# A change to a kernel

A Trainium2 kernel in raw Bass. Each change is traced through the code before it is run; then its result is given, and at the end why.

## The inputs

The reference program's inputs, by name, type and shape:

~~~text
x: float32 [2048, 256]
adj: float32 [2048, 2048]
L0_gnn_Wq: float32 [256, 2048]
L0_gnn_Wk: float32 [256, 2048]
L0_gnn_Wv: float32 [256, 2048]
L0_gnn_Wout: float32 [2048, 256]
L1_gnn_W1: float32 [256, 64]
L1_gnn_W2: float32 [64, 64]
L1_gnn_W3: float32 [256, 64]
L1_gnn_U1: float32 [2, 256, 256]
L1_gnn_U2: float32 [2, 256, 256]
L1_gnn_U3: float32 [2, 256, 256]
L1_gnn_gamma: float32 [256]
L1_gnn_beta: float32 [256]
L2_gnn_W: float32 [256, 256]
L2_gnn_b: float32 [256]
L3_gnn_weight: float32 [256, 256]
~~~

## The kernel

This version passes the check below. Parts that the changes do not touch are left out, as marked.

~~~python
from contextlib import ExitStack
import concourse.bass as bass
from concourse import mybir
F32 = mybir.dt.float32
F16 = mybir.dt.float16
BF16 = mybir.dt.bfloat16
I32 = mybir.dt.int32
U32 = mybir.dt.uint32
ALU = mybir.AluOpType
ACT = mybir.ActivationFunctionType
X = mybir.AxisListType.X
ABSMAX = bass.bass_isa.ReduceOp.absmax
ds = bass.ds
P = 128
N, D, HEADS = 2048, 256, 8
T = N // P
KC = D // P
CH = N // (N // HEADS)
ROWS = N // HEADS
BANK = 512
# ... lines 21 to 23 left out
P_SCALE = 32768.0
VW_SCALE = 2.0 ** -7
LN_EPS = 1e-5
LO_GAIN = 2048.0
DEG_SCALE = 0.25
A_SCALE = 64.0
X_SCALE = 1024.0
# ... lines 31 to 38 left out
class Chain:
    def __init__(self, engine, sem, base=0):
        self.engine, self.sem, self.base, self.n = engine, sem, base, 0
# ... lines 42 to 44 left out
    def wait(self):
        self.engine.wait_ge(self.sem, self.base + self.n)
    def note(self, ins):
        self.n += 1
        ins.then_inc(self.sem, 1)
# ... lines 50 to 62 left out
def build(nc, a, out):
    g = ExitStack()
    def sb(stack, name, shape, dt=F32):
        return stack.enter_context(nc.sbuf_tensor(name, shape, dt))
    def ps(stack, name, shape, dt=F32):
        return stack.enter_context(nc.psum_tensor(name, shape, dt))
    with g:
        def phase(run, *args, **kwargs):
            own = []
            def sem(name):
                own.append(nc.alloc_semaphore(name))
                return own[-1]
            run(nc, sb, ps, sem, *args, **kwargs)
            nc.clear_and_free_semaphores(own)
            nc.all_engine_barrier()
        bias_d = nc.dram_tensor("bias_scratch", (T, P, BW), F32, kind="Internal").ap()
        at_d = nc.dram_tensor("adjT_scratch", (T, P, 2 * N), F16, kind="Internal").ap()
        x_d = nc.dram_tensor("x_scratch", (P, T, D), F32, kind="Internal").ap()
        acc = sb(g, "acc", [P, T, D])
        ident = sb(g, "ident", [P, P])
        am = sb(g, "am", [P, 4])
        winv = sb(g, "winv", [P, 4])
        sc = sb(g, "sc", [P, 8])
        halfp = sb(g, "halfp", [P, T])
        deg = sb(g, "deg", [P, 2, T])
        with ExitStack() as c:
            WH = [sb(c, f"w{n}_hi", [P, KC, N], F16) for n in "qkv"]
            WL = [sb(c, f"w{n}_lo", [P, KC, N], F16) for n in "qkv"]
            hT_hi = sb(c, "hT_hi", [P, KC, N], F16)
            hT_lo = sb(c, "hT_lo", [P, KC, N], F16)
            phase(setup, a, bias_d, acc, ident, am, winv, sc, halfp, WH, WL, hT_hi, hT_lo)
            phase(adjacency, a["adj"], bias_d, at_d, sc, ident, deg)
            phase(attend, a["L0_gnn_Wout"], bias_d, acc, ident, winv, sc, WH, WL, hT_hi, hT_lo)
# ... lines 96 to 108 stand in the diff
                QT, KT = sb(c1, "logit_q", [P, N]), sb(c1, "logit_k", [P, N])
                for step in range(2):
                    X_ = (Y, XA)[step]
                    phase(refresh, f"qk{step}", acc if step == 0 else XA, X_, ident, halfp, norm=(step == 0),
                          logits=(w1, w2, w3, QT, KT), parts=Xp, rows=X_SCALE)
                    phase(nucleus, f"nuc{step}", QT, KT, Xp, XA, ident,
# ... lines 115 to 132 stand in the diff
    x_loaded, rest_loaded = sem("x_loaded"), sem("rest_loaded")
    dve, pool = sem("setup_dve"), sem("setup_pool")
    extremes, largest, powers, w_hi, stats_done = sem("extremes"), sem("largest"), sem("powers"), sem("w_hi"), sem("stats_done")
    rstd_done, centred, rectified, h_tp, h_hi, h_lo = (sem(s) for s in ("rstd_done", "centred", "rectified", "h_tp", "h_hi", "h_lo"))
    ident_made = sem("ident_made")
    with ExitStack() as c:
        stage = [sb(c, f"w_stage{n}", [P, KC, N]) for n in range(3)]
        hx = sb(c, "hx", [P, T, D])
        stats, mv = sb(c, "stats", [P, T, 6]), sb(c, "mv", [P, T, 2])
        rstd = sb(c, "rstd", [P, T])
        ext = sb(c, "ext", [P, 8])
        wo = acc
        tp = [ps(c, f"h_tp{n}", [P, BANK]) for n in range(2)]
        block = nc.Block()
        with block:
            @block.sync
            def _(sp):
                sp.dma_start(hx[:, :, :], a["x"].rearrange("(t p) d -> p t d", p=P)).then_inc(x_loaded, 16)
                for n, w in enumerate(("Wq", "Wk", "Wv")):
                    sp.dma_start(stage[n][:, :, :], a["L0_gnn_" + w].rearrange("(k p) n -> p k n", p=P)).then_inc(w_loaded[n], 16)
                sp.dma_start(wo[:, :, :], a["L0_gnn_Wout"].rearrange("(t p) d -> p t d", p=P)).then_inc(w_loaded[3], 16)
                sp.wait_ge(extremes, 1)
                for q in range(2):
                    sp.dma_start(acc[:, :, :].rearrange("p (c q) d -> p c q d", q=2)[:, :, q, :],
                                 nodes(a["x"])[:, :, q, :]).then_inc(rest_loaded, 16)
                sp.wait_ge(rest_loaded, 32)
            @block.gpsimd
            def _(pl):
                nc.gpsimd.memset(ident[:, :], 0.0).then_inc(pool, 1)
                pl.wait_ge(pool, 1)
                nc.gpsimd.affine_select(out=ident[:, :], in_=ident[:, :], compare_op=ALU.not_equal, fill=1.0, base=0,
                                        pattern=[[-1, P]], channel_multiplier=1).then_inc(ident_made, 1)
                nc.gpsimd.memset(halfp[:, :], -0.5).then_inc(pool, 1)
                pl.wait_ge(stats_done, 1)
                nc.gpsimd.tensor_scalar(rstd[:, :], mv[:, :, 1], LN_EPS, None, ALU.add).then_inc(pool, 1)
                pl.wait_ge(pool, 3)
                nc.gpsimd.tensor_tensor(rstd[:, :], rstd[:, :], halfp[:, :], ALU.pow).then_inc(rstd_done, 1)
                pl.wait_ge(extremes, 1)
                nc.gpsimd.partition_all_reduce(am[:, :], ext[:, 0:4], P, ABSMAX).then_inc(largest, 1)
# ... lines 172 to 208 left out
            def _(s):
                for t in range(T):
                    s.wait_ge(centred, t + 1)
                    nc.scalar.activation(hx[:, t, :], hx[:, t, :], ACT.Relu, scale=H_SCALE).then_inc(rectified, 1)
                s.wait_ge(powers, 1)
                for n in range(3):
                    nc.scalar.activation(WH[n][:, :, :], stage[n][:, :, :], ACT.Copy, scale=winv[:, n:n + 1]).then_inc(w_hi, 1)
                for b in range(2 * T // 4):
                    k, t0 = b % KC, b // KC * BANK
                    s.wait_ge(h_tp, b + 1)
                    nc.scalar.activation(hT_hi[:, k, t0:t0 + BANK], tp[b % 2][:, :], ACT.Copy).then_inc(h_hi, 1)
            @block.tensor
            def _(pe):
                pe.wait_ge(ident_made, 1)
                pe.wait_ge(rectified, T)
                for b in range(2 * T // 4):
                    k, t0 = b % KC, b // KC * 4
                    if b >= 2:
                        pe.wait_ge(h_lo, b - 1)
                    for t in range(4):
                        last = nc.tensor.transpose(tp[b % 2][:, t * P:(t + 1) * P], hx[:, t0 + t, k * P:(k + 1) * P], ident[:, :])
                    last.then_inc(h_tp, 1)
def adjacency(nc, sb, ps, sem, adj, bias_d, at_d, sc, ident, deg):
    loaded = [sem(f"adj_loaded{q}") for q in range(2)]
    (doubled, zeroed, made, dve, tposed, hi_done, lo_done, summed) = (
        sem("adj_" + s) for s in ("doubled", "zeroed", "made", "dve", "tposed", "hi", "lo", "summed"))
    stored = [sem(f"bias_stored{q}") for q in range(2)]
    at_stored = [sem(f"at_stored{q}") for q in range(2)]
    rows = adj.rearrange("(q p c) m -> c q p m", q=2, p=P, c=CH)
    with ExitStack() as c:
        A = [sb(c, f"adj_rows{q}", [P, N]) for q in range(2)]
        W = [sb(c, f"adj_twice{q}", [P, N]) for q in range(2)]
# ... lines 241 to 243 left out
        AT = [sb(c, f"adjT{q}", [P, 2, T, P], F16) for q in range(2)]
        col = sb(c, "col_parts", [P, T, T])
        twice = sb(c, "row_twice", [P, T])
        TP = [ps(c, f"adj_tp{n}", [P, BANK]) for n in range(4)]
        FREE = 2
        block = nc.Block()
        with block:
            @block.sync
            def _(sp):
                def store(i, q):
                    sp.wait_ge(made, 2 * i + q + 1 + FREE)
                    sp.dma_start(bias_d[ds(2 * i + q, 1), :, :].rearrange("a p m -> p (a m)"), B[q][:, :]).then_inc(stored[q], 16)
                    sp.wait_ge(lo_done, 8 * i + 4 * q + 4 + 4)
                    sp.dma_start(at_d[ds(2 * i + q, 1), :, :].rearrange("a p m -> p (a m)"),
                                 AT[q][:, :, :, :].rearrange("p x m n -> p (x m n)")).then_inc(at_stored[q], 16)
                for q in range(2):
                    sp.dma_start(A[q][:, :], rows[0, q, :, :]).then_inc(loaded[q], 16)
                with sp.Fori(0, CH) as i:
                    for q in range(2):
                        store(i, q)
                for q in range(2):
                    sp.wait_ge(stored[q], 16 * CH + 16)
                    sp.wait_ge(at_stored[q], 16 * CH + 16)
            @block.tensor
            def _(pe):
                with pe.Fori(0, CH) as i:
                    for q in range(2):
                        pe.wait_ge(loaded[q], 16 * i + 16)
                        rows_q = permuted(A[q][:, :])
                        for b in range(4):
                            pe.wait_ge(lo_done, 8 * i + 4 * q + b + 1)
                            for m in range(4):
                                t = 4 * b + m
                                last = nc.tensor.transpose(TP[b][:, m * P:(m + 1) * P], rows_q[:, t // 2, t % 2 * P:(t % 2 + 1) * P], ident[:, :])
                            last.then_inc(tposed, 1)
            @block.scalar
            def _(s):
                def tile(i, q):
                    s.wait_ge(loaded[q], 16 * i + 16)
                    s.wait_ge(made, 2 * i + q + 1)
                    nc.scalar.activation(W[q][:, :], A[q][:, :], ACT.Copy, scale=sc[:, 2:3],
                                         accum_out=twice[:, ds(2 * i + q, 1)]).then_inc(doubled, 1)
                    s.wait_ge(at_stored[q], 16 * i + 16)
                    for b in range(4):
                        s.wait_ge(tposed, 8 * i + 4 * q + b + 1)
                        nc.scalar.activation(AT[q][:, 0, 4 * b:4 * b + 4, :].rearrange("p a b -> p (a b)"), TP[b][:, :], ACT.Copy,
                                             scale=A_SCALE).then_inc(hi_done, 1)
                with s.Fori(0, CH - 1) as i:
                    for q in range(2):
                        tile(i, q)
                        s.wait_ge(doubled, 2 * i + q + 1)
                        s.wait_ge(zeroed, 2 * i + q + 1)
                        s.dma_start(A[q][:, :], rows[ds(i + 1, 1), q, :, :].rearrange("a p m -> p (a m)")).then_inc(loaded[q], 16)
                for q in range(2):
                    tile(CH - 1, q)
# ... lines 299 to 337 left out
def attend(nc, sb, ps, sem, wout, bias_d, acc, ident, winv, sc, WH, WL, hT_hi, hT_lo):
# ... lines 339 to 346 left out
    with ExitStack() as c:
        VT = [sb(c, f"vT_{n}", [P, KC, N], F16) for n in ("hi", "lo")]
        QT = [sb(c, f"qT_{n}", [P, KC, N], F16) for n in ("hi", "lo")]
        KT = [sb(c, f"kT_{n}", [P, KC, N], F16) for n in ("hi", "lo")]
        VW = [sb(c, f"vw_{n}", [P, T, D], F16) for n in ("hi", "lo")]
        WO = [sb(c, f"wo_{n}", [P, KC, D], F16) for n in ("hi", "lo")]
# ... lines 353 to 356 left out
        PT = [[sb(c, f"pT{q}_{n}", [P, T, P], F16) for n in ("hi", "lo")] for q in range(2)]
        small = sb(c, "att_small", [P, 2, 8])
        minus = sb(c, "minus", [P, 1])
        L = [ps(c, f"logits{n}", [P, 2 * BANK]) for n in range(2)]
        VP = [ps(c, f"vw_ps{n}", [P, BANK]) for n in range(2)]
        AV = [ps(c, f"av{n}", [P, D]) for n in range(2)]
# ... lines 363 to 370 left out
        block = nc.Block()
        with block:
# ... lines 373 to 407 left out
            def _(pe):
                def project(h, n):
                    kind = kinds[n]
                    with pe.Fori(0, 2) as u:
# ... lines 412 to 416 left out
                        for b in range(4):
# ... lines 418 to 427 left out
                            else:
                                pe.wait_ge(bank_free, KQV * h + 8 * n + 4 * u + b + 1)
                                for m in range(2):
                                    o = bank[b][:, m * ROWS:(m + 1) * ROWS]
                                    for k in range(KC):
                                        for w, x in ((0, 0), (0, 1), (1, 0)):
                                            W = (WH, WL)[w][kind[0]]
                                            hT = (hT_hi, hT_lo)[x]
                                            last = nc.tensor.matmul(o, W[:, k, ds((4 * u + b) * D + m * P, P)], hT[:, k, ds(h * ROWS, ROWS)],
                                                                    start=(k == 0 and w == x == 0), stop=(k == 1 and w == 1))
                            last.then_inc(proj, 1)
                def qk(i, t, first=None):
                    if first is not None:
                        pe.wait_ge(bank_free, KQV * (first + 1) + BANKS_FREE)
                    for half in range(2):
                        pe.wait_ge(logits_read, 2 * i + half + READS_FREE - 1)
                        for b in range(2):
                            o = L[half][:, b * BANK:(b + 1) * BANK]
                            c0 = half * 2 * BANK + b * BANK
                            for k in range(KC):
                                for w, x in ((0, 0), (0, 1), (1, 0)):
                                    last = nc.tensor.matmul(o, QT[w][:, k, ds(t * P, P)], KT[x][:, k, c0:c0 + BANK],
                                                            start=(k == 0 and w == x == 0), stop=(k == 1 and w == 1))
                        last.then_inc(scores, 1)
                def av(i, par, h):
# ... lines 453 to 456 left out
                    for m in range(T):
                        for w, x in ((0, 0), (0, 1), (1, 0)):
                            last = nc.tensor.matmul(AV[par][:, :], PT[par][w][:, m, :], VW[x][:, m, :],
# ... lines 460 to 619 left out
def prepare(nc, sb, ps, sem, a, deg, scales, ident, ident16, halfp, w1, w2, w3, gb, sc, acc, x_d):
    loaded, stored, dve, bases, powed, vec_done, spread, ratios, largest = (sem("prep_" + s) for s in (
        "loaded", "stored", "dve", "bases", "powed", "vec", "spread", "ratios", "largest"))
    with ExitStack() as c:
# ... lines 624 to 629 left out
        block = nc.Block()
        with block:
            @block.sync
            def _(sp):
                sp.dma_start(row[:, 0:D], a["L1_gnn_gamma"].rearrange("(a d) -> a d", a=1)).then_inc(loaded, 16)
                sp.dma_start(row[:, D:2 * D], a["L1_gnn_beta"].rearrange("(a d) -> a d", a=1)).then_inc(loaded, 16)
                sp.dma_start(w1[:, :, :], a["L1_gnn_W1"].rearrange("(k p) n -> p k n", p=P)).then_inc(loaded, 16)
                for n in range(2):
                    sp.dma_start(w3[:, :, n, :], a["L1_gnn_W3"].rearrange("(k p) n -> p k n", p=P)).then_inc(loaded, 16)
                    sp.dma_start(w2[:, n, :], a["L1_gnn_W2"]).then_inc(loaded, 16)
                sp.dma_start(x_d, acc[:, :, :]).then_inc(stored, 16)
                sp.wait_ge(loaded, 16 * 7)
                sp.wait_ge(stored, 16)
            @block.vector
            def _(v):
                link = Chain(v, dve)
                link(nc.vector.memset(ones[:, :], 1.0))
                link(nc.vector.tensor_scalar(ident16[:, :], ident[:, :], A_SCALE, None, ALU.mult))
                link(nc.vector.tensor_scalar(scales[:, 0:2, :], deg[:, :, :], 1.0, 1e-12, ALU.add, ALU.max))
                link(nc.vector.reciprocal(scales[:, 0:2, :], scales[:, 0:2, :]))
                link(nc.vector.scalar_tensor_tensor(out=ratio[:, :], in0=deg[:, 0, :], scalar=1.0, in1=scales[:, 1, :],
                                                    op0=ALU.add, op1=ALU.mult))
                nc.vector.tensor_reduce(top[:, 0:1], ratio[:, :], X, ALU.max).then_inc(ratios, 1)
                link(nc.vector.tensor_scalar(base[:, 0, :], deg[:, 0, :], 1e-8, None, ALU.add))
                link(nc.vector.tensor_scalar(zero[:, :], deg[:, 0, :], 1.0, 0.0, ALU.add, ALU.is_equal))
                nc.vector.scalar_tensor_tensor(out=base[:, 1, :], in0=deg[:, 0, :], scalar=1.0, in1=zero[:, :],
# ... lines 656 to 658 left out
                nc.vector.tensor_tensor(scales[:, 3, :], scales[:, 3, :], zero[:, :], ALU.mult).then_inc(vec_done, 1)
                v.wait_ge(largest, 1)
                link(nc.vector.tensor_scalar(top[:, 1:2].bitcast(U32), top[:, 1:2].bitcast(U32), 0x7F800000, None, ALU.bitwise_and))
                link(nc.vector.tensor_scalar(sc[:, 7:8], top[:, 1:2], 1.0 / X_SCALE, None, ALU.mult))
                nc.vector.reciprocal(sc[:, 6:7], sc[:, 7:8]).then_inc(vec_done, 1)
                v.wait_ge(loaded, 16 * 7)
                nc.vector.tensor_scalar(w3[:, :, :, :], w3[:, :, :, :], 0.5, None, ALU.mult).then_inc(vec_done, 1)
                v.wait_ge(spread, 1)
                nc.vector.tensor_copy(gb[:, :, :].rearrange("p a d -> p (a d)"), bc[:, :]).then_inc(vec_done, 1)
            @block.gpsimd
            def _(pl):
                pl.wait_ge(bases, 1)
                for n in range(2):
                    last = nc.gpsimd.tensor_tensor(scales[:, 2 + n, :], base[:, n, :], halfp[:, :], ALU.pow)
                last.then_inc(powed, 1)
                pl.wait_ge(ratios, 1)
                nc.gpsimd.partition_all_reduce(top[:, 1:2], top[:, 0:1], P, ABSMAX).then_inc(largest, 1)
            @block.tensor
            def _(pe):
# ... lines 678 to 684 stand in the diff
        w0, w3 = sb(c, "l2_w", [P, KC, D]), sb(c, "l3_w", [P, KC, D])
        row, ones = sb(c, "l2_b_row", [1, D]), sb(c, "l2_ones", [1, P])
        ext, top = sb(c, "l3_ext", [P, 4]), sb(c, "l3_top", [P, 4])
        tp, bc = ps(c, "l2_tp", [P, BANK]), ps(c, "l2_bc", [P, D])
        block = nc.Block()
        with block:
            @block.sync
            def _(sp):
# ... lines 693 to 698 stand in the diff
                pe.wait_ge(loaded, 48)
                pe.wait_ge(one, 1)
                for k in range(KC):
                    for o in range(KC):
                        nc.tensor.transpose(tp[:, k * D + o * P:k * D + (o + 1) * P], w0[:, o, k * P:(k + 1) * P], ident[:, :])
                nc.tensor.matmul(bc[:, :], ones[:, :], row[:, :], start=True, stop=True).then_inc(turned, 1)
            @block.gpsimd
            def _(pl):
                pl.wait_ge(extreme, 1)
                nc.gpsimd.partition_all_reduce(top[:, 0:1], ext[:, 2:3], P, ABSMAX).then_inc(largest, 1)
            @block.vector
            def _(v):
                link = Chain(v, dve)
                nc.vector.memset(ones[:, :], 1.0).then_inc(one, 1)
                link.note(nc.vector.tensor_scalar(l2_in[:, :], scales[:, 2, :], DEG_SCALE, None, ALU.mult))
                v.wait_ge(loaded, 48)
                link(nc.vector.tensor_reduce(ext[:, 0:1], w3[:, :, :], mybir.AxisListType.XY, ALU.max, apply_absolute_value=True))
                nc.vector.tensor_scalar(ext[:, 2:3], ext[:, 0:1], 1e-30, None, ALU.max).then_inc(extreme, 1)
                v.wait_ge(turned, 1)
                nc.vector.tensor_copy(wT[:, :, :].rearrange("p k d -> p (k d)"), tp[:, :]).then_inc(copied, 1)
                nc.vector.tensor_copy(bb[:, :], bc[:, :]).then_inc(copied, 1)
                v.wait_ge(largest, 1)
                link(nc.vector.tensor_scalar(top[:, 0:1].bitcast(U32), top[:, 0:1].bitcast(U32), 0x7F800000, None, ALU.bitwise_and))
                link(nc.vector.tensor_scalar(top[:, 1:2], top[:, 0:1], 1.0 / 64.0, None, ALU.mult))
                link(nc.vector.reciprocal(top[:, 2:3], top[:, 1:2]))
                link.note(nc.vector.tensor_scalar(l3_in[:, :], scales[:, 3, :], top[:, 2:3], None, ALU.mult))
                link.note(nc.vector.tensor_scalar(l3_out[:, :], scales[:, 3, :], top[:, 1:2], None, ALU.mult))
def normalize_onto(nc, sb, ps, sem, name, src, halfp, gb, add, stored):
    stats_done, rstd_done, dve, scaled, shifted, loaded, summed = (
        sem(f"{name}_{s}") for s in ("stats_done", "rstd_done", "dve", "scaled", "shifted", "loaded", "summed"))
    with ExitStack() as c:
        stats, mv, rstd = sb(c, name + "_stats", [P, T, 6]), sb(c, name + "_mv", [P, T, 2]), sb(c, name + "_rstd", [P, T])
        block = nc.Block()
        with block:
            @block.sync
            def _(sp):
                sp.dma_start(add[:, :, :], stored).then_inc(loaded, 16)
            @block.gpsimd
            def _(pl):
                pl.wait_ge(stats_done, 1)
                nc.gpsimd.tensor_tensor(rstd[:, :], rstd[:, :], halfp[:, :], ALU.pow).then_inc(rstd_done, 1)
                pl.wait_ge(loaded, 16)
                for t in range(T):
                    nc.gpsimd.tensor_tensor(add[:, t, :], add[:, t, :], gb[:, 1, :], ALU.add).then_inc(shifted, 1)
            @block.vector
            def _(v):
                link = Chain(v, dve)
                normalize_stats(nc, v, link, src, stats, mv)
                nc.vector.tensor_scalar(rstd[:, :], mv[:, :, 1], LN_EPS, None, ALU.add).then_inc(stats_done, 1)
                for t in range(T):
                    nc.vector.scalar_tensor_tensor(out=src[:, t, :], in0=src[:, t, :], scalar=mv[:, t, 0:1], in1=gb[:, 0, :],
                                                   op0=ALU.subtract, op1=ALU.mult).then_inc(scaled, 1)
                v.wait_ge(rstd_done, 1)
                v.wait_ge(scaled, T)
                for t in range(T):
                    v.wait_ge(shifted, t + 1)
                    nc.vector.scalar_tensor_tensor(out=add[:, t, :], in0=src[:, t, :], scalar=rstd[:, t:t + 1], in1=add[:, t, :],
                                                   op0=ALU.mult, op1=ALU.add).then_inc(summed, 1)
def refresh(nc, sb, ps, sem, name, src, dst, ident, halfp, norm=False, weight=None, onto=None, logits=None,
            parts=None, rows=None, bias=None, lo_gain=None):
    (stats_done, rstd_done, dve, centred, ready, tp_s, xt_s, prod_s, u_read, q_s, q_read, w_loaded, scaled, biased, w2_s, w2_read) = (
        sem(f"{name}_{s}") for s in ("stats_done", "rstd_done", "dve", "centred", "ready", "turned", "xT", "product", "u_read",
                                     "qk", "qk_read", "w_loaded", "scaled", "biased", "w2", "w2_read"))
    QUAD = 4
    QUADS = T // QUAD
    turn = weight is not None or logits is not None
    with ExitStack() as c:
# ... lines 766 to 769 left out
        if turn:
            xT = [sb(c, f"{name}_xT{n}", [P, KC, BANK]) for n in range(2)]
            TP = [[ps(c, f"{name}_tp{n}{k}", [P, BANK]) for k in range(KC)] for n in range(2)]
        if weight is not None:
            W = sb(c, name + "_w", [P, KC, D])
            U = [ps(c, f"{name}_u{n}", [P, BANK]) for n in range(2)]
        if logits is not None:
            w1, w2, w3, QT, KT = logits
            Q, K = ps(c, name + "_q", [64, BANK]), ps(c, name + "_k", [P, BANK])
            w2x, w3x = w2[:, :, :].rearrange("p a n -> p (a n)"), w3[:, :, :, :].rearrange("p k a n -> p k (a n)")
        block = nc.Block()
        with block:
            if weight is not None:
                @block.sync
                def _(sp):
                    sp.dma_start(W[:, :, :], weight.rearrange("(k p) d -> p k d", p=P)).then_inc(w_loaded, 16)
            @block.gpsimd
            def _(pl):
                if norm:
                    pl.wait_ge(stats_done, 1)
                    nc.gpsimd.tensor_tensor(rstd[:, :], rstd[:, :], halfp[:, :], ALU.pow).then_inc(rstd_done, 1)
                if bias is not None:
                    for t in range(T):
                        pl.wait_ge(centred, t + 1)
                        nc.gpsimd.tensor_tensor(bias[0][:, t, :], bias[0][:, t, :], bias[1][:, :], ALU.add).then_inc(biased, 1)
            if turn:
                @block.tensor
                def _(pe):
                    def turned(b):
                        if norm:
                            pe.wait_ge(ready, QUAD * b + QUAD)
                        if b >= 2:
                            pe.wait_ge(xt_s, KC * (b - 1))
                        for k in range(KC):
                            for m in range(QUAD):
                                last = nc.tensor.transpose(TP[b % 2][k][:, m * P:(m + 1) * P], dst[:, QUAD * b + m, k * P:(k + 1) * P], ident[:, :])
                        last.then_inc(tp_s, 1)
                    def products(b):
                        pe.wait_ge(xt_s, KC * (b + 1))
                        x = xT[b % 2]
                        if weight is not None:
                            if b:
                                pe.wait_ge(u_read, QUAD * b)
                            for m in range(QUAD):
                                for k in range(KC):
                                    last = nc.tensor.matmul(U[m // 2][:, m % 2 * D:(m % 2 + 1) * D], x[:, k, m * P:(m + 1) * P], W[:, k, :],
                                                            start=(k == 0), stop=(k == 1))
                        if logits is not None:
                            if b:
                                pe.wait_ge(q_read, 2 * b)
                            for o, w in ((Q, w1[:, :, :]), (K, w3x)):
                                for k in range(KC):
                                    last = nc.tensor.matmul(o[:, :], w[:, k, :], x[:, k, :], start=(k == 0), stop=(k == 1))
                        last.then_inc(prod_s, 1)
# ... lines 824 to 836 left out
            def _(s):
                for b in range(QUADS + 2):
# ... lines 839 to 848 left out
                    if parts and b >= 2:
                        for t in range(QUAD * (b - 2), QUAD * (b - 1)):
# ... lines 851 to 854 left out
                            nc.scalar.activation(rest[:, t, :], dst[:, t, :], ACT.Copy,
                                                 scale=rows if isinstance(rows, float) else rows[:, t:t + 1]).then_inc(scaled, 1)
            @block.vector
            def _(v):
                link = Chain(v, dve)
                def read(b):
                    v.wait_ge(prod_s, b + 1)
                    if weight is not None:
# ... lines 863 to 872 left out
                def cut(b):
                    tiles = range(QUAD * b, QUAD * b + QUAD)
                    v.wait_ge(scaled, QUAD * b + QUAD)
                    for t in tiles:
                        link.note(nc.vector.tensor_copy(parts[0][:, t, :], rest[:, t, :]))
                    link.wait()
                    for t in tiles:
                        to = parts[1] if lo_gain is None else rest
                        link.note(nc.vector.tensor_tensor(to[:, t, :], rest[:, t, :], parts[0][:, t, :], ALU.subtract))
                    if lo_gain is not None:
                        link.wait()
                        for t in tiles:
                            link.note(nc.vector.tensor_scalar(parts[1][:, t, :], rest[:, t, :], lo_gain, None, ALU.mult))
                if norm:
                    normalize_stats(nc, v, link, src, stats, mv)
                    nc.vector.tensor_scalar(rstd[:, :], mv[:, :, 1], LN_EPS, None, ALU.add).then_inc(stats_done, 1)
                    v.wait_ge(rstd_done, 1)
                    for t in range(T):
                        nc.vector.tensor_scalar(dst[:, t, :], src[:, t, :], mv[:, t, 0:1], rstd[:, t:t + 1],
                                                ALU.subtract, ALU.mult).then_inc(centred, 1)
                for b in range(QUADS):
                    if turn:
                        read(b)
                    if parts and b:
                        cut(b - 1)
                if parts:
                    cut(QUADS - 1)
                if logits is not None:
# ... lines 901 to 913 stand in the diff
        PR = [ps(c, f"{name}_pr{m}", [P, BANK]) for m in range(2)]
        TP = [ps(c, f"{name}_tp{n}", [P, BANK]) for n in range(2)]
# ... lines 916 to 943 stand in the diff
                    if weight is None:
                        return
                    pe.wait_ge(xs_s, t + 1 + FREE)
                    pe.wait_ge(u_free, t + 1)
                    for k in range(KC):
                        last = nc.tensor.transpose(TP[b][:, k * P:(k + 1) * P], xs[b][:, k * P:(k + 1) * P], ident[:, :])
                    last.then_inc(tp_s, 1)
                    pe.wait_ge(xt_s, t + 1)
# ... lines 952 to 965 stand in the diff
                def scale_rows(t, b):
                    s.wait_ge(prod, t + 1)
                    s.wait_ge(u_free, t + 1)
                    nc.scalar.activation(xs[b][:, :], PR[b][:, 0:D], ACT.Relu if weight is None else ACT.Copy,
                                         scale=rsc[:, 0, ds(t, 1)]).then_inc(xs_s if lo_gain is None else first_s, 1)
                def weighted(t, b):
                    if weight is None:
                        return
                    s.wait_ge(tp_s, t + 1)
                    nc.scalar.activation(xT[b][:, :], TP[b][:, 0:D], ACT.Copy).then_inc(xt_s, 1)
                s.wait_ge(u_free, FREE)
                scale_rows(0, 0)
                with s.Fori(0, T // 2 - 1) as j:
                    scale_rows(2 * j + 1, 1)
                    weighted(2 * j, 0)
                    scale_rows(2 * j + 2, 0)
                    weighted(2 * j + 1, 1)
# ... lines 983 to 986 left out
            def _(v):
                link = Chain(v, dve)
                link(nc.vector.tensor_scalar(rsc[:, 0, :], rows, 1.0 / (scale * A_SCALE), None, ALU.mult))
                link(nc.vector.tensor_scalar(rsc[:, 1, :], rsc[:, 0, :], 1.0 / (lo_gain or 1.0), None, ALU.mult))
                nc.vector.memset(xs[0][:, :], 0.0).then_inc(xs_s, FREE)
                v.wait_ge(xs_s, FREE)
                nc.vector.memset(xs[0][:, :], 0.0).then_inc(u_free, FREE)
                v.wait_ge(u_free, FREE)
                def here(x, t):
                    return x[:, ds(t, 1), :].rearrange("p a d -> p (a d)")
                def scaled(t, b):
                    if lo_gain is not None:
                        v.wait_ge(first_s, t + 1)
                        nc.vector.scalar_tensor_tensor(out=xs[b][:, :], in0=PR[b][:, D:2 * D], scalar=rsc[:, 1, ds(t, 1)], in1=xs[b][:, :],
                                                       op0=ALU.mult, op1=ALU.add).then_inc(xs_s, 1)
                    if weight is None:
                        v.wait_ge(xs_s, t + 1 + FREE)
                        nc.vector.tensor_tensor(here(target, t), here(target, t), xs[b][:, :], ALU.add).then_inc(u_free, 1)
                def add(t, b):
                    if weight is not None:
                        v.wait_ge(u_s, t + 1)
                        nc.vector.tensor_tensor(here(target, t), here(target, t), UP[b][:, 0:D], ALU.add).then_inc(u_free, 1)
# ... lines 1009 to 1017 left out
def nucleus(nc, sb, ps, sem, name, QT, KT, parts, out, ident, diffusion):
    weights, at_d, scales, ident16, y, sc, Xp, Xf, Xb, step = diffusion
    jobs = [(Xp, 2)] if step == 0 else [(Xf, 1), (Xb, 1)]
    (u_loaded, hi_loaded, lo_loaded, s_prod, rsc_s, xs_s, parts_s, rest_cut, s_tp, s_xt, weighted, y_s) = (
        sem(f"{name}_{s}") for s in ("u_loaded", "at_hi", "at_lo", "s_product", "row_scales", "xs", "xs_hi", "xs_lo", "xs_turned",
                                     "xs_T", "weighted", "y"))
    (scores, peaked, exped, masked_s, rs_s, tp_s, hi_s, rest_s, lo_s, prod_s, out_s, minus_made) = (
        sem(f"{name}_{s}") for s in ("scores", "peaked", "exped", "masked", "kept_inverse", "turned", "hi", "rest", "lo", "product",
                                     "out", "minus_made"))
    (asked, flagged, pchain) = (sem(f"{name}_{s}") for s in ("asked", "flagged", "pool_chain"))
    C = CUTS[step]
    LAST = T - G
    RING = (4, 1)[step]
    with ExitStack() as c:
# ... lines 1032 to 1036 left out
        PT = [sb(c, f"{name}_pT{n}", [P, T, P], F16) for n in ("hi", "lo")]
# ... lines 1038 to 1059 left out
        U = sb(c, name + "_u", [P, FACTORS, KC, D])
# ... lines 1061 to 1063 left out
        L = [ps(c, f"{name}_l{n}", [P, N]) for n in range(2)]
        TP = [L[1][:, n * BANK:(n + 1) * BANK] for n in range(2)]
        SP = L[1][:, 3 * BANK:4 * BANK]
        PR = [L[1][:, 2 * BANK:2 * BANK + D], SP[:, 0:D]]
# ... lines 1068 to 1071 left out
        block = nc.Block()
        with block:
            @block.sync
            def _(sp):
                for n, u in enumerate(weights):
                    sp.dma_start(U[:, n, :, :], u.rearrange("(k p) d -> p k d", p=P)).then_inc(u_loaded, 16)
                for t in range(T):
                    if t:
                        sp.wait_ge(s_prod, len(jobs) * t)
                    sp.dma_start(AH[:, :, :].rearrange("p m n -> p (m n)"), at_d[t, :, 0:N]).then_inc(hi_loaded, 16)
                    sp.dma_start(AL[:, :, :].rearrange("p m n -> p (m n)"), at_d[t, :, N:2 * N]).then_inc(lo_loaded, 16)
            @block.tensor
            def _(pe):
                def diffuse_tile(t):
# ... lines 1086 to 1092 left out
                    for n, (rows, _) in enumerate(jobs):
# ... lines 1094 to 1098 left out
                        for part in rows:
                            last = nc.tensor.matmul(o, ident16[:, :], part[:, t, :], start=False, stop=(part is rows[1]))
                        last.then_inc(s_prod, 1)
                    pe.wait_ge(xs_s, 2 * t + 2)
                    for r in range(2):
                        for k in range(KC):
                            last = nc.tensor.transpose(TP[0][:, r * D + k * P:r * D + (k + 1) * P], xs[:, t % RING, r, k * P:(k + 1) * P], ident[:, :])
                    for k in range(KC if FACTORS == 3 else 0):
                        last = nc.tensor.transpose(TP[1][:, k * P:(k + 1) * P], out[:, t, k * P:(k + 1) * P], ident[:, :])
# ... lines 1108 to 1116 left out
                def logits(g, k):
# ... lines 1118 to 1120 left out
                    for b in range(4):
                        last = nc.tensor.matmul(scores_in(i)[:, b * BANK:(b + 1) * BANK], QT[:, i * P:(i + 1) * P], KT[:, b * BANK:(b + 1) * BANK],
                                                start=True, stop=True)
                    last.then_inc(scores, 1)
                def multiply(g, k):
# ... lines 1126 to 1129 left out
                    def turn(q):
                        if 4 * i + q:
                            pe.wait_ge(hi_s, 4 * i + q)
                        for m in range(4):
                            last = nc.tensor.transpose(TP[0][:, m * P:(m + 1) * P], tokens(q, m), ident[:, :])
# ... lines 1135 to 1144 left out
                    def times(q):
                        pe.wait_ge(lo_s, 4 * i + q + 1)
                        for m in range(4 * q, 4 * q + 4):
                            for x, y in ((0, 0), (0, 1), (1, 0)):
                                last = nc.tensor.matmul(PR[k % 2], PT[x][:, m, :], parts[y][:, m, :],
# ... lines 1150 to 1169 left out
                def last_tiles():
                    def turn(k, q):
# ... lines 1172 to 1178 left out
                        for m in range(4):
                            last = nc.tensor.transpose(L[0][:, q * BANK + m * P:q * BANK + (m + 1) * P],
# ... lines 1181 to 1185 left out
                    for k in range(G):
                        i = LAST + k
                        pe.wait_ge(out_s, i - 1)
                        for q in range(4):
                            pe.wait_ge(lo_s, 4 * i + q + 1)
                            for m in range(4 * q, 4 * q + 4):
                                for x, y in ((0, 0), (0, 1), (1, 0)):
                                    last = nc.tensor.matmul(PR[k % 2], PT[x][:, m, :], parts[y][:, m, :],
# ... lines 1194 to 1300 left out
            def _(pl):
                link = Chain(pl, pchain)
                def spread(n):
                    pl.wait_ge(asked, n)
                    link(nc.gpsimd.partition_all_reduce(got[:, :], ask[:, :], P, ABSMAX))
                    nc.gpsimd.tensor_copy(flag[:, :], got[:, :]).then_inc(flagged, 1)
                for n in range((9, 4)[step]):
                    spread(n + 1)
# ... lines 1309 to 1681 left out
    stored = sem("out_stored")
    block = nc.Block()
    with block:
        @block.sync
        def _(sp):
            for q in range(2):
                sp.dma_start(nodes(out)[:, :, q, :], acc[:, :, :].rearrange("p (c q) d -> p c q d", q=2)[:, :, q, :]).then_inc(stored, 16)
            sp.wait_ge(stored, 32)
_INS = ["x", "adj", "L0_gnn_Wq", "L0_gnn_Wk", "L0_gnn_Wv", "L0_gnn_Wout", "L1_gnn_W1", "L1_gnn_W2", "L1_gnn_W3", "L1_gnn_U1",
        "L1_gnn_U2", "L1_gnn_U3", "L1_gnn_gamma", "L1_gnn_beta", "L2_gnn_W", "L2_gnn_b", "L3_gnn_weight"]
def kernel(**inputs):
# ... lines 1693 to 1698 left out
    for name in _INS:
        a = _np.ascontiguousarray(inputs[name])
        arrays[f"in_{name}_dram"] = a
        args[name] = nc.dram_tensor(f"in_{name}_dram", a.shape, _mybir.dt.from_np(a.dtype), kind="ExternalInput").ap()
# ... lines 1703 to 1706 left out
~~~

## The check

Each version is built for the chip and then run in the instruction-level simulator with its race detector on. The run must end, and the outputs must be finite and agree with the reference within bounds. A version can fail by a data race, a semaphore race, a deadlock, NaN or inf, wrong values, a read of memory that it has not written, or a refusal by the build. The simulator fills memory that was never written with NaN and refuses most reads of bytes that still belong to an earlier tile.

## Change 1, to the kernel above

~~~diff
--- before.py
+++ after.py
@@ -96,13 +96,13 @@
         scales = sb(g, "scales", [P, 4, T])
         ident16 = sb(g, "ident16", [P, P], BF16)
         with ExitStack() as c:
-            w1, w3 = sb(c, "w1", [P, KC, 64]), sb(c, "w3", [P, KC, 2, 64])
-            w2 = sb(c, "w2", [64, 2, 64])
             gb = sb(c, "gamma_beta", [P, 2, D])
             Y = sb(c, "y", [P, T, D])
             XA = acc
-            phase(prepare, a, deg, scales, ident, ident16, halfp, w1, w2, w3, gb, sc, acc, x_d)
             with ExitStack() as c1:
+                w1, w3 = sb(c1, "w1", [P, KC, 64]), sb(c1, "w3", [P, KC, 2, 64])
+                w2 = sb(c1, "w2", [64, 2, 64])
+                phase(prepare, a, deg, scales, ident, ident16, halfp, w1, w2, w3, gb, sc, acc, x_d)
                 Xp = [sb(c1, f"x_{n}", [P, T, D], F16) for n in ("hi", "lo")]
                 Xf = [sb(c1, f"xf_{n}", [P, T, D], F16) for n in ("hi", "lo")]
                 Xb = [sb(c1, f"xb_{n}", [P, T, D], F16) for n in ("hi", "lo")]
@@ -115,18 +115,20 @@
                           ([a["L1_gnn_U1"][step], a["L1_gnn_U2"][step]] + [a["L1_gnn_U3"][0]] * step, at_d, scales, ident16, Y, sc,
                            Xp, Xf, Xb, step))
                 phase(refresh, "u3", XA, XA, ident, halfp, weight=a["L1_gnn_U3"][1], onto=Y)
-            phase(normalize_onto, "l1out", Y, halfp, gb, acc, x_d)
-        with ExitStack() as c:
-            H = sb(c, "h", [P, T, D])
-            wT = sb(c, "l2_wT", [P, KC, D])
+            H = Y
+            AT = sb(c, "adjT", [P, T, 2, T, P], F16)
+            at_here = [nc.alloc_semaphore(f"adjT_here{t}") for t in range(T)]
+            wT = gb
             bb = sb(c, "l2_bias", [P, D])
             l2_in, l3_in, l3_out = (sb(c, n, [P, T]) for n in ("l2_in", "l3_in", "l3_out"))
             Hq = [sb(c, f"h_{n}", [P, T, D], F16) for n in ("hi", "lo")]
-            phase(last_weights, a, ident, wT, bb, scales, l2_in, l3_in, l3_out)
+            phase(normalize_onto, "l1out", Y, halfp, gb, acc, x_d)
+            phase(last_weights, a, ident, wT, bb, scales, l2_in, l3_in, l3_out, at_d, AT, at_here)
             phase(refresh, "l2h", acc, H, ident, halfp, norm=True, parts=Hq, rows=l2_in[:, :], bias=(acc, bb), lo_gain=LO_GAIN)
-            phase(diffuse, "l2d", at_d, ident, None, acc, Hq, DEG_SCALE, scales[:, 2, :], wT, LO_GAIN)
+            phase(diffuse, "l2d", AT, at_here, ident, None, acc, Hq, DEG_SCALE, scales[:, 2, :], wT, LO_GAIN)
             phase(refresh, "l3h", acc, H, ident, halfp, norm=True, weight=a["L3_gnn_weight"], parts=Hq, rows=l3_in[:, :])
-            phase(diffuse, "l3d", at_d, ident, ident16, acc, Hq, 1.0, l3_out[:, :], None, None)
+            phase(diffuse, "l3d", AT, at_here, ident, ident16, acc, Hq, 1.0, l3_out[:, :], None, None)
+            nc.clear_and_free_semaphores(at_here)
         phase(finish, acc, out)
 def setup(nc, sb, ps, sem, a, bias_d, acc, ident, am, winv, sc, halfp, WH, WL, hT_hi, hT_lo):
     w_loaded = [sem(f"{w}_loaded") for w in ("wq", "wk", "wv", "wout")]
@@ -678,7 +680,7 @@
                 pe.wait_ge(loaded, 16 * 7)
                 pe.wait_ge(dve, 1)
                 nc.tensor.matmul(bc[:, :], ones[:, :], row[:, :], start=True, stop=True).then_inc(spread, 1)
-def last_weights(nc, sb, ps, sem, a, ident, wT, bb, scales, l2_in, l3_in, l3_out):
+def last_weights(nc, sb, ps, sem, a, ident, wT, bb, scales, l2_in, l3_in, l3_out, at_d, AT, at_here):
     loaded, turned, copied, one, dve, extreme, largest = (
         sem("lastw_" + s) for s in ("loaded", "turned", "copied", "one", "dve", "extreme", "largest"))
     with ExitStack() as c:
@@ -693,6 +695,8 @@
                 sp.dma_start(w3[:, :, :], a["L3_gnn_weight"].rearrange("(k p) n -> p k n", p=P)).then_inc(loaded, 16)
                 sp.dma_start(w0[:, :, :], a["L2_gnn_W"].rearrange("(k p) n -> p k n", p=P)).then_inc(loaded, 16)
                 sp.dma_start(row[:, :], a["L2_gnn_b"].rearrange("(a d) -> a d", a=1)).then_inc(loaded, 16)
+                for t in range(T):
+                    sp.dma_start(AT[:, t, :, :, :].rearrange("p x m n -> p (x m n)"), at_d[t, :, :]).then_inc(at_here[t], 16)
                 sp.wait_ge(loaded, 48)
             @block.tensor
             def _(pe):
@@ -901,13 +905,11 @@
                     for b in range(QUADS):
                         v.wait_ge(w2_s, b + 1)
                         nc.vector.tensor_copy(QT[:, b * BANK:(b + 1) * BANK], TP[b // 2][b % 2][:, :]).then_inc(w2_read, 1)
-def diffuse(nc, sb, ps, sem, name, at_d, ident, ident16, target, parts, scale, rows, weight, lo_gain):
-    at_loaded = [sem(f"{name}_at_loaded{n}") for n in range(2)]
+def diffuse(nc, sb, ps, sem, name, AT, at_here, ident, ident16, target, parts, scale, rows, weight, lo_gain):
     prod, first_s, xs_s, tp_s, xt_s, u_s, u_free, dve = (sem(f"{name}_{s}") for s in (
         "product", "first", "scaled", "turned", "xt", "weighted", "free", "dve"))
     FREE = 2
     with ExitStack() as c:
-        AT = [sb(c, f"{name}_at{n}", [P, 2, T, P], F16) for n in range(2)]
         xs = [sb(c, f"{name}_xs{n}", [P, D]) for n in range(2)]
         xT = [sb(c, f"{name}_xT{n}", [P, D]) for n in range(2)]
         rsc = sb(c, f"{name}_row_scales", [P, 2, T])
@@ -916,28 +918,21 @@
         UP = [ps(c, f"{name}_up{n}", [P, BANK]) for n in range(2)]
         block = nc.Block()
         with block:
-            @block.sync
-            def _(sp):
-                with sp.Fori(0, T // 2) as j:
-                    for b in range(2):
-                        sp.wait_ge(xs_s, 2 * j + b + 1)
-                        sp.dma_start(AT[b][:, :, :, :].rearrange("p x m n -> p (x m n)"),
-                                     at_d[ds(2 * j + b, 1), :, :].rearrange("a p m -> p (a m)")).then_inc(at_loaded[b], 16)
             @block.tensor
             def _(pe):
-                def multiply(t, b, half):
-                    pe.wait_ge(at_loaded[b], 16 * (half + 1))
+                def multiply(t, b):
+                    pe.wait_ge(at_here[t], 16)
                     pe.wait_ge(xs_s, t + 1)
                     low_sum = 0 if lo_gain is None else 1
                     for o, pairs in enumerate([[(0, 0), (1, 0)] + [(0, 1)] * (1 - low_sum), [(0, 1)] * low_sum]):
                         for m in range(T if pairs else 0):
                             for x, y in pairs:
-                                last = nc.tensor.matmul(PR[b][:, o * D:(o + 1) * D], AT[b][:, x, m, :], parts[y][:, m, :],
+                                last = nc.tensor.matmul(PR[b][:, o * D:(o + 1) * D], AT[:, t, x, m, :], parts[y][:, m, :],
                                                         start=(m == 0 and (x, y) == pairs[0]),
                                                         stop=(ident16 is None and m == T - 1 and (x, y) == pairs[-1]))
                     if ident16 is not None:
                         for y, part in enumerate(parts):
-                            last = nc.tensor.matmul(PR[b][:, 0:D], ident16[:, :], part[:, ds(t, 1), :].rearrange("p a d -> p (a d)"),
+                            last = nc.tensor.matmul(PR[b][:, 0:D], ident16[:, :], part[:, t, :],
                                                     start=False, stop=(y == 1))
                     last.then_inc(prod, 1)
                 def weigh(t, b):
@@ -952,14 +947,10 @@
                     for k in range(KC):
                         last = nc.tensor.matmul(UP[b][:, 0:D], xT[b][:, k * P:(k + 1) * P], weight[:, k, :], start=(k == 0), stop=(k == 1))
                     last.then_inc(u_s, 1)
-                multiply(0, 0, 0)
-                with pe.Fori(0, T // 2 - 1) as j:
-                    multiply(2 * j + 1, 1, j)
-                    weigh(2 * j, 0)
-                    multiply(2 * j + 2, 0, j + 1)
-                    weigh(2 * j + 1, 1)
-                multiply(T - 1, 1, T // 2 - 1)
-                weigh(T - 2, 0)
+                multiply(0, 0)
+                for t in range(1, T):
+                    multiply(t, t % 2)
+                    weigh(t - 1, (t - 1) % 2)
                 weigh(T - 1, 1)
             @block.scalar
             def _(s):
~~~

### Trace

1. The diff, hunk by hunk.
 - Build, first part: `w1`, `w3`, `w2` and `prepare` move from scope `c` into `c1`.
 - Build, second part: `H = Y` and `wT = gb`. `AT` [P, T, 2, T, P] F16 and sixteen semaphores `at_here` are allocated in `c`, beside `bb`, `l2_in`, `l3_in`, `l3_out` and `Hq`. `normalize_onto` runs after these allocations. `nc.clear_and_free_semaphores(at_here)` stands before `phase(finish, ...)`.
 - `last_weights`: new arguments and sixteen loads of `at_d[t]` into `AT[:, t]`, each raising `at_here[t]` by 16.
 - `diffuse`: `at_loaded`, the local `AT` pair and the sync block go. `multiply` waits on `at_here[t]`, and the tensor loop is unrolled.

2. Do `w1`, `w2`, `w3` outlive their use? They are written in `prepare` and read through `logits=(w1, w2, w3, QT, KT)` inside `c1`. The later phases do not name them. The peak inside `c1` holds the same tensors as before. This closes.

3. Does SBUF hold the new set? Bytes per partition:
 - Outer scope: `acc` 16384, `ident` 512, `am` and `winv` 32, `sc` 32, `halfp` 64, `deg` 128, `scales` 256, `ident16` 256. Sum 17664.
 - Scope `c`: `gb` 2048, `Y` 16384, `AT` 16·2·16·128·2 = 131072, `bb` 1024, three [P, T] tensors 192, `Hq` 16384. Sum 167104. Running total 184768.
 - The largest phase is `l3h`: `xT` 2·2·512·4 = 8192 and `W` 2048. The lines allocating `rest` and the statistics are left out. By use, `rest` spans T·D and would be 16384 in F32, with about 576 for `stats`, `mv` and `rstd`. Sum 27200.
 - Total 211968. The Trainium skill's SBUF page gives 224 KiB less 16 KiB of descriptor scratch, so about 208 KiB (about 212,800 bytes). That leaves about 800 bytes. It fits on these numbers, though narrowly. `diffuse` adds only 4096 + 128 and is far below.

4. Is `H = Y` safe? `normalize_onto` reads `Y` as `src` and leaves its result in `add = acc`. The next writer of `Y` is `l2h`, with `dst = H`, from `src = acc`, after the phase barrier. `l3h` writes `H` again from `acc`, and `diffuse` never reads `H`. This closes.

5. Is `wT = gb` safe? Both are [P, 2, D] F32 with KC = 2. The last reads of `gb` are in `normalize_onto`. The write is `nc.vector.tensor_copy(wT[:, :, :]..., tp[:, :])` in `last_weights`, one phase and one barrier later. `l2d` reads `weight[:, k, :]`, and nothing writes `gb` in between. This closes.

6. Do the `AT` loads fill the right bytes? `at_d[t, :, :]` is [128, 4096] F16. `AT[:, t, :, :, :]` flattens to 2·16·128 = 4096. The order x, m, n is the one the removed load used. Both row sets span 128 partitions, and each row is 8 KiB. `at_d` was stored in `adjacency`, whose sync queue waits `at_stored[q] >= 16 * CH + 16`.

7. The sync queue of `last_weights` waits only for `loaded >= 48`. Can `AT` be read early? Its loads may cross the phase barrier. Each has its own semaphore, which no phase clears, since `own` holds only that phase's. `pe.wait_ge(at_here[t], 16)` precedes every use of `AT[:, t]`; for t = 0, 7 and 15 it names exactly that tile's DMA. The DMA page says that the full 16 means all data has landed, and no two DMAs share a semaphore. In `l3d` the same waits hold again, with the values still 16. Nothing rewrites `AT`, and `l2h` and `l3h` allocate above it. This closes.

8. The removed sync block waited on `xs_s`. Did that wait protect anything else? It protected the AT ring, which is gone. The PSUM reuse of `PR[b]` rests on `pe.wait_ge(xs_s, t + 1)`, with FREE = 2 added at the start. For t = 0 the need is 1 and 2 is present. For t = 1, 2 is present. For t = 2 the need is 3, so tile 0 has been scaled out of `PR[0]`. For t = 15 the need is 16, so fourteen tiles, 0 to 13, are done. Tile 13 used `PR[1]`, as tile 15 does.

9. Does unrolling keep the order? Old: m0, then m1 w0 m2 w1, up to m14 w13, then m15 w14 w15. New: m0; t = 1 gives m1 w0; t = 2 gives m2 w1; t = 15 gives m15 w14; then w15. The order is the same. The scalar loop starts with `scale_rows(0, 0)` and runs row 2j+1, weighted 2j, so its order still matches. No cycle appears. `part[:, t, :]` is [128, 256] F16, the same bytes as the former `ds` view. The accumulation flags are unchanged.

10. What orders the final clear? `phase` ends with `nc.clear_and_free_semaphores(own)` and then `nc.all_engine_barrier()`. The barrier after the clear keeps the next user of a freed number behind it. The new line clears and frees `at_here` with no barrier after it. On the earlier side it is ordered: the last waits on `at_here` are in `l3d`, and that phase's barrier follows them.

11. On the later side, `phase(finish, acc, out)` follows directly. It calls `sem("out_stored")`, which takes a number from the pool that has just received sixteen. The sync queue then issues `sp.dma_start(...).then_inc(stored, 16)` twice and `sp.wait_ge(stored, 32)`. If the number is one of `at_here`, its old value is 16. Nothing printed orders the clear before those increments and that wait, unless it runs on the sync queue. A late clear would lose increments, and an early wait could be met by 16 old plus 16 new.

12. Is reuse of such a number likely? `at_here` was allocated while all phase numbers were free, so a lowest-first pool hands `at_here[0]` to `stored`, and a last-freed-first pool hands out one of the sixteen. Only an oldest-first pool would avoid it. The clearing engine and the pool order are not printed, nor whether a block's entry synchronises the engines. The Trainium skill describes the engines as independent instruction streams synchronised only through semaphores, so program text alone gives no order.

13. Weighing. Data movement, aliases, loop order and PSUM reuse close. Space closes with about 1 KiB left, which is a smaller risk. The open place is `nc.clear_and_free_semaphores(at_here)` without the barrier that every other clear has, just before `out_stored` is allocated and used. The expected first failure is a semaphore race between that clear and the increments and wait of `finish`, conditional on number reuse.

Verdict before the run: it fails with a semaphore race (chance of passing: 43 in 100).

### Result

The version failed with a semaphore race.

~~~text
SemaphoreRace: SP (I-21185) increments semaphore 100:out_stored from 0 to 16 but is not ordered after Pool (I-21181), which cleared it: on hardware the increment may land before that and be discarded.
~~~

## Trying a fix

Steps 10 to 12 found this fault. The message confirms their open points: Pool performs the clear (I-21181), and `out_stored` received number 100, one just freed from `at_here`; SP's increment from 0 to 16 is I-21185. The repair supplies the barrier that `phase` places after its own clear.

~~~diff
--- before.py
+++ after.py
@@ -130,4 +130,5 @@
             phase(diffuse, "l3d", AT, at_here, ident, ident16, acc, Hq, 1.0, l3_out[:, :], None, None)
             nc.clear_and_free_semaphores(at_here)
+            nc.all_engine_barrier()
         phase(finish, acc, out)
 def setup(nc, sb, ps, sem, a, bias_d, acc, ident, am, winv, sc, halfp, WH, WL, hT_hi, hT_lo):
~~~

The barrier puts Pool's clear before every SP instruction of `finish`, so both increments and the wait for 32 start from an ordered zero. All waits on `at_here` precede the barrier of `l3d`, so the clear itself stays ordered. No bytes are added. What remains is that a value error or the narrow space total of step 3 could still show, but the build and the run reached `finish`, which makes space unlikely. Chance of passing: 91 in 100.

The patched version passed the check.

The run confirms that a barrier between the clear and `finish` suffices; the patched version was not run on a chip. The patch cures the fault and keeps the whole change. It gives up only the freedom of the engines to enter `finish` while Pool still clears. The run does not show that the aliases or the early loads would hold outside the simulator. No second printed clear lacks a barrier.

## Why change 1 failed

The rule is that a semaphore number may be raised again only in order after the clear that freed it, since an increment outside that order may be discarded. It comes from the message; the Trainium skill's architecture page supports it, as engines run in parallel and synchronize only through semaphores. Before the change, `at_loaded` belonged to `phase`, whose barrier followed its clear. On a chip, a lost increment could leave `sp.wait_ge(stored, 32)` unmet; if the clear came later still, the old 16 could let that wait pass too early (not run).

The trace in hindsight. The forecast was right. Steps 10 and 11 decided it, by setting the missing barrier beside the immediate allocation of `out_stored`. Recounted: 17664 + 167104 = 184768 bytes, plus 27200 gives 211968, which is about 800 under the roughly 212,800 available. The tensor order in step 9 and the sixteen separate waits in step 7 also hold.

Step 12 rested on a guess about the pool order and on the unprinted clearing engine. The message settles both as far as needed. Step 3 rested on the left-out `rest` and statistics. The build did finish, so space sufficed. The patched version keeps the same tensors and the same close margin, and its pass clears the aliases and loads in the simulator only.

To carry over. When semaphores are allocated outside a kernel's phase helper, check that every increment of, and wait on, a semaphore that may reuse a freed number is ordered after the clear. A barrier between the clear and the first such use gives that order; so does a wait on another semaphore that is raised after the clear.
